# A change to a kernel

A Trainium2 kernel in Tile for eight cores. Each change is traced through the code before it is run; then its result is given, and at the end why.

## The inputs

From the reference program:

~~~python
kernel_name = 'mk_xattn_seq_d2_seqx_r4_41b850'
~~~

The reference program's inputs, by name, type and shape, before any split over the cores:

~~~text
x: bfloat16 [8, 512, 256]
ctx_1024: bfloat16 [8, 1024, 256]
L0_xattn_W_qkv: bfloat16 [768, 256]
L0_xattn_b_qkv: bfloat16 [768]
L0_xattn_W_o: bfloat16 [256, 256]
L0_xattn_b_o: bfloat16 [256]
L0_xattn_ln_gamma: bfloat16 [256]
L0_xattn_ln_beta: bfloat16 [256]
L1_xattn_Wq: bfloat16 [256, 256]
L1_xattn_bq: bfloat16 [256]
L1_xattn_Wk: bfloat16 [256, 256]
L1_xattn_bk: bfloat16 [256]
L1_xattn_Wv: bfloat16 [256, 256]
L1_xattn_bv: bfloat16 [256]
L1_xattn_Wo: bfloat16 [256, 256]
L1_xattn_bo: bfloat16 [256]
L1_xattn_ln_gamma: bfloat16 [256]
L1_xattn_ln_beta: bfloat16 [256]
~~~

## The kernel

This version passes the check below.

~~~python
import concourse.bass as bass
from concourse import mybir
BF = mybir.dt.bfloat16
F32 = mybir.dt.float32
I32 = mybir.dt.int32
ALU = mybir.AluOpType
ACTF = mybir.ActivationFunctionType
AX = mybir.AxisListType
ET = mybir.EngineType
ALL8 = ("core_a", "core_b", "hbm")
GROUPS = [list(range(8))]
TWO_ONES = 1.003662109375
def input_shard_spec():
    return {"x": (ALL8, None, None), "ctx_1024": (ALL8, None, None)}
def kernel(tc, ins, outs):
    from contextlib import ExitStack
    import struct
    nc = tc.nc
    P = 128
    NQT, NKT, QB = 4, 8, 256
    two_ones = struct.unpack("<f", struct.pack("<I", 0x3F803F80))[0]
    V, A, G, T, S = nc.vector, nc.scalar, nc.gpsimd, nc.tensor, nc.sync
    with ExitStack() as es:
        const = es.enter_context(tc.tile_pool(name="const", bufs=1))
        work = es.enter_context(tc.tile_pool(name="work", bufs=2))
        pp = es.enter_context(tc.tile_pool(name="pp", bufs=6))
        psS = es.enter_context(tc.tile_pool(name="psS", bufs=2, space=bass.MemoryType.PSUM))
        psM = es.enter_context(tc.tile_pool(name="psM", bufs=2, space=bass.MemoryType.PSUM))
        es.enter_context(tc.manual_schedule(engines={ET.PE, ET.Activation, ET.DVE, ET.SP}))
        ct = lambda shape, dt, name: const.tile(shape, dt, name=name)
        wt = lambda shape, dt, name: work.tile(shape, dt, name=name, tag=name)
        wqkv = [ct([P, 2, 256], BF, f"wqkv{i}") for i in range(3)]
        wsrc = ins["L0_xattn_W_qkv"][:, :].rearrange("(t p) c -> p t c", p=P)
        ctx = [ct([P, 4, 256], BF, f"ctx{i}") for i in range(2)]
        csrc = ins["ctx_1024"][0, :, :].rearrange("(p t) c -> p t c", p=P)
        xs = [ct([P, 2, 256], BF, f"xs{i}") for i in range(2)]
        xsrc = ins["x"][0, :, :].rearrange("(p t) c -> p t c", p=P)
        S.dma_start(out=ctx[0][:], in_=csrc[:, 0:4, :])
        A.dma_start(out=wqkv[1][:], in_=wsrc[:, 2:4, :])
        S.dma_start(out=xs[0][:], in_=xsrc[:, 0:2, :])
        A.dma_start(out=wqkv[0][:], in_=wsrc[:, 0:2, :])
        S.dma_start(out=ctx[1][:], in_=csrc[:, 4:8, :])
        A.dma_start(out=wqkv[2][:], in_=wsrc[:, 4:6, :])
        A.preload_act_table_set("natural_log_exp_and_others")
        ident = ct([P, P], BF, "ident")
        G.memset(ident[:], 1.0)
        G.affine_select(out=ident[:], in_=ident[:], compare_op=ALU.is_equal, fill=0.0, base=0,
                        pattern=[[-1, P]], channel_multiplier=1)
        u32 = lambda ap: ap.bitcast(F32)
        brow = ct([32, P], BF, "brow")
        G.memset(u32(brow[:]), 0.0)
        bqkv = ins["L0_xattn_b_qkv"]
        csplit = lambda ap: ap.rearrange("(c p) -> c p", p=P)
        def padded_bias(row, src):
            d = brow[row:row + 4, :]
            s = src.rearrange("(a j e d) -> a e j d", a=2, j=4, e=2)
            for a in range(2):
                for e in range(2):
                    r = row + 2 * a + e
                    G.dma_start(out=brow[r:r + 1, :].rearrange("o (j e d) -> o j e d", e=2, d=16)[:, :, e, :], in_=s[a:a + 1, e, :, :])
        padded_bias(0, bqkv[0:256])
        G.dma_start(out=brow[8:10, :], in_=csplit(bqkv[256:512]))
        wqT = [ct([P, 2, 2, 2, 4, 2, 16], BF, f"wqT{l}") for l in range(2)]
        G.memset(u32(wqT[0][:].rearrange("p c a e j f d -> p (c a e j f d)")), 0.0)
        vaug = [[ct([P, 16, 32], BF, f"vaug{l}_{k}") for k in range(NKT)] for l in range(2)]
        for k in range(NKT):
            G.memset(u32(vaug[0][k][:])[:, :, 8:16], two_ones)
        padded_bias(4, ins["L1_xattn_bq"][:])
        G.dma_start(out=brow[10:12, :], in_=csplit(ins["L1_xattn_bk"][:]))
        G.dma_start(out=brow[16:18, :], in_=csplit(ins["L1_xattn_ln_gamma"][:]))
        G.dma_start(out=brow[18:20, :], in_=csplit(ins["L1_xattn_ln_beta"][:]))
        G.dma_start(out=brow[20:22, :], in_=csplit(bqkv[512:768]))
        G.dma_start(out=brow[22:24, :], in_=csplit(ins["L1_xattn_bv"][:]))
        S.dma_start(out=xs[1][:], in_=xsrc[:, 2:4, :])
        wo = [ct([P, 2, 256], BF, f"wo{l}") for l in range(2)]
        S.dma_start(out=wo[0][:], in_=ins["L0_xattn_W_o"][:, :].rearrange("(t p) c -> p t c", p=P))
        w1 = {"Wo": wo[1]}
        for n in ("Wk", "Wv", "Wq"):
            w1[n] = ct([P, 2, 256], BF, "w1" + n)
        for n in ("Wk", "Wv", "Wq", "Wo"):
            S.dma_start(out=w1[n][:], in_=ins["L1_xattn_" + n][:, :].rearrange("(t p) c -> p t c", p=P))
        bc = {}
        for n, key in (("bo0", "L0_xattn_b_o"), ("g0", "L0_xattn_ln_gamma"), ("b0", "L0_xattn_ln_beta"), ("bo1", "L1_xattn_bo")):
            bc[n] = ct([P, 256], BF, "bc_" + n)
            S.dma_start(out=bc[n][:], in_=ins[key][:].partition_broadcast(P))
        ones = ct([P, P], F32, "ones")
        G.memset(ones[:], 1.0)
        G.memset(u32(wqT[1][:].rearrange("p c a e j f d -> p (c a e j f d)")), 0.0)
        wop = [ct([P, 2, 4, 4, 32], BF, f"wop{l}") for l in range(2)]
        for l in range(2):
            G.memset(u32(wop[l][:].rearrange("p o g j e -> p (o g j e)")), 0.0)
        for k in range(NKT):
            G.memset(u32(vaug[1][k][:])[:, :, 8:16], two_ones)
        biasT = ct([P, 32], F32, "biasT")
        def copy(out, in_, eng):
            A.copy(out, in_) if eng is A else eng.tensor_copy(out, in_)
        ctxT = [ct([P, 2, 512], BF, f"ctxT{i}") for i in range(2)]
        xT = [ct([P, 2, QB], BF, f"xT{i}") for i in range(2)]
        kT = [[ct([P, 1024], BF, f"kT{l}_{a}") for a in range(2)] for l in range(2)]
        qT = [[[ct([P, QB], BF, f"qT{l}_{b}_{g}") for g in range(4)] for b in range(2)] for l in range(2)]
        def mtile(n, dt):
            return psM.tile([P, n], dt, name="mt", tag="m")
        def stile(n, dt):
            return psS.tile([P, n], dt, name="st_", tag="s")
        def t_ctx(i, c, eng, alloc=mtile):
            ps = alloc(512, BF)
            for k in range(4):
                T.transpose(ps[:, k * P:(k + 1) * P], ctx[i][:, k, c * P:(c + 1) * P], ident[:])
            copy(ctxT[i][:, c, :], ps[:], eng)
        def t_x(i, eng, alloc=mtile):
            ps = alloc(512, BF)
            for c in range(2):
                for k in range(2):
                    T.transpose(ps[:, (2 * c + k) * P:(2 * c + k + 1) * P], xs[i][:, k, c * P:(c + 1) * P], ident[:])
            copy(xT[i][:].rearrange("p c q -> p (c q)"), ps[:], eng)
        def t_w(src, dst, eng, alloc=mtile):
            ps = alloc(512, BF)
            for c in range(2):
                for o in range(2):
                    T.transpose(ps[:, (2 * c + o) * P:(2 * c + o + 1) * P], src[:, o, c * P:(c + 1) * P], ident[:])
            copy(dst[:].rearrange("p c o -> p (c o)"), ps[:], eng)
        def t_wq(src, dst, engs, alloc=mtile):
            ps = alloc(512, BF)
            for c in range(2):
                for o in range(2):
                    T.transpose(ps[:, (2 * c + o) * P:(2 * c + o + 1) * P], src[:, o, c * P:(c + 1) * P], ident[:])
            v = ps[:].rearrange("p (n j e d) -> p n j e d", n=4, j=4, e=2)
            for e in range(2):
                d = dst[:].rearrange("p c a e j f d -> p (c a) e j f d")
                copy(d[:, :, e, :, e, :], v[:, :, :, e, :], engs[e])
        def evac(out, ps, scale, b, eng):
            if eng is A:
                A.activation(out, ps, ACTF.Identity, bias=b, scale=(1.0 if scale is None else scale))
            elif scale is None:
                V.tensor_scalar(out, ps, b, None, ALU.add)
            else:
                V.tensor_scalar(out, ps, scale, b, ALU.mult, ALU.add)
        def proj_k(l, a, h, w, scale, bcol, eng, alloc=mtile):
            ps = alloc(512, F32)
            for c in range(2):
                T.matmul(ps[:], w[:, c, a * P:(a + 1) * P], ctxT[h][:, c, :], start=(c == 0), stop=(c == 1))
            evac(kT[l][a][:, h * 512:(h + 1) * 512], ps[:], scale, biasT[:, bcol + a:bcol + a + 1], eng)
        def proj_q(l, b, g, srcT, scale, bcol, eng, alloc=mtile):
            ps = alloc(QB, F32)
            for c in range(2):
                T.matmul(ps[:], wqT[l][:, c, g // 2, g % 2].rearrange("p j f d -> p (j f d)"), srcT[:, c, :],
                         start=(c == 0), stop=(c == 1))
            evac(qT[l][b][g][:], ps[:], scale, biasT[:, bcol + g:bcol + g + 1], eng)
        def proj_v(l, kt, w, scale, eng, alloc=mtile):
            ps = alloc(256, F32)
            i = kt // 4
            for c in range(2):
                T.matmul(ps[:], ctxT[i][:, c, (kt % 4) * P:(kt % 4 + 1) * P], w[:, c, :], start=(c == 0), stop=(c == 1))
            o = vaug[l][kt][:, :, 0:16]
            v = ps[:].rearrange("p (h d) -> p h d", d=16)
            if scale is None:
                copy(o, v, eng)
            else:
                V.tensor_scalar(o, v, scale, None, ALU.mult)
        units = [(l, b, g, kp, j) for l in range(2) for b in range(2) for g in range(4) for kp in range(4) for j in range(4)]
        sizes = [3] * 84 + [2, 2]
        steps, p0 = [], 0
        for n in sizes:
            steps.append(list(range(p0, p0 + n)))
            p0 += n
        S_t, P_t, acc, onT = {}, {}, {}, {}
        where = {}
        def scores(s):
            st = psS.tile([P, 3, 2, QB], F32, name="st", tag="s")
            S_t[s] = st
            for kk in range(2):
                for i, u in enumerate(steps[s]):
                    l, b, g, kp, j = units[u]
                    kt = kp * 2 + kk
                    T.matmul(st[:, i, kk, :], kT[l][g // 2][32 * j:32 * j + 32, kt * P:(kt + 1) * P],
                             qT[l][b][g][32 * j:32 * j + 32, :], start=True, stop=True)
        def expo(s):
            n = len(steps[s])
            pt = pp.tile([P, 3, 2, QB], BF, name="pt", tag="pt")
            A.activation(pt[:, 0:n], S_t[s][:, 0:n], ACTF.Exp, scale=0.25)
            for i, u in enumerate(steps[s]):
                where[u] = (pt, i)
        def norm(l, b, g):
            a = acc[(l, b, g)]
            t1 = wt([P, QB // 32, 32], F32, "t1")
            V.transpose(t1[:].rearrange("p b e -> p (b e)"), a[:])
            rec = wt([P, QB // 32, 1], F32, "rec")
            V.reciprocal(rec[:], t1[:, :, 16:17])
            t2 = wt([P, QB // 32, 32], BF, "t2")
            V.tensor_tensor(t2[:], t1[:], rec[:].to_broadcast([P, QB // 32, 32]), ALU.mult)
            V.transpose(onT[(l, b)][:, g, :], t2[:].rearrange("p b e -> p (b e)"))
        def pv(us):
            fin = []
            for u in us:
                l, b, g, kp, j = units[u]
                if kp == 0 and j == 0:
                    if g == 0:
                        onT[(l, b)] = ct([P, 4, QB], BF, f"onT{l}_{b}")
                    acc[(l, b, g)] = mtile(QB, F32)
                if kp == 3 and j == 3:
                    fin.append((l, b, g))
            for kk in range(2):
                for u in us:
                    l, b, g, kp, j = units[u]
                    pt, i = where[u]
                    kt = kp * 2 + kk
                    h = (g // 2) * 8 + 2 * j + g % 2
                    T.matmul(acc[(l, b, g)][32 * j:32 * j + 32, :], vaug[l][kt][:, h, :], pt[:, i, kk, :],
                             start=(kt == 0), stop=(kt == NKT - 1))
            for f in fin:
                norm(*f)
        def out_proj(o, w, t):
            ps = mtile(256, F32)
            for g in range(4):
                T.matmul(ps[:], o[:, g, t * P:(t + 1) * P], w[:, g, :], start=(g == 0), stop=(g == 3))
            return ps
        woT = [ct([P, 4, 256], BF, f"woT{l}") for l in range(2)]
        woTp = [ct([P, 2, 256], BF, f"woTp{l}") for l in range(2)]
        bof = [ct([P, 256], F32, f"bof{l}") for l in range(2)]
        def wo_pad(l, src):
            for o in range(2):
                for a in range(2):
                    G.tensor_copy(wop[l][:, o, 2 * a:2 * a + 2, :, 0:16].rearrange("p e j d -> p j e d"),
                                  src[:, o, a * P:(a + 1) * P].rearrange("p (j e d) -> p j e d", e=2, d=16))
        def t_wo(l, gs, eng):
            ps = mtile(512, BF)
            for k, g in enumerate(gs):
                for o in range(2):
                    T.transpose(ps[:, (2 * k + o) * P:(2 * k + o + 1) * P], wop[l][:, o, g].rearrange("p j e -> p (j e)"), ident[:])
            copy(woT[l][:, gs[0]:gs[0] + 2, :].rearrange("p g o -> p (g o)"), ps[:], eng)
        bvl = [ct([P, 2, P], BF, f"bvl{l}") for l in range(2)]
        def bo_fold(l, scale, bcast):
            ps = mtile(256, F32)
            for c in range(2):
                V.tensor_copy(bvl[l][:, c, :], biasT[:, 20 + 2 * l + c:21 + 2 * l + c].to_broadcast([P, P]))
            for c in range(2):
                T.matmul(ps[:], bvl[l][:, c, :], woTp[l][:, c, :], start=(c == 0), stop=(c == 1))
            if scale is None:
                V.tensor_tensor(bof[l][:], ps[:], bcast[:], ALU.add)
            else:
                V.scalar_tensor_tensor(bof[l][:], ps[:], scale, bcast[:], ALU.mult, ALU.add)
        xb0 = [ct([P, 256], F32, f"xb0_{t}") for t in range(NQT)]
        xb1 = [ct([P, 256], F32, f"xb1_{t}") for t in range(NQT)]
        gam, tern = {}, {}
        def quant(n):
            part = ct([P, 1], F32, "part" + n)
            V.tensor_reduce(part[:], w1[n][:].rearrange("p t c -> p (t c)"), AX.X, ALU.add, apply_absolute_value=True)
            ps = mtile(1, F32)
            T.matmul(ps[:], ones[:], part[:], start=True, stop=True)
            gm = ct([P, 1], F32, "gam" + n)
            V.tensor_scalar(gm[:], ps[:], 1.0 / 65536, None, ALU.mult)
            thr = ct([P, 2], F32, "thr" + n)
            V.tensor_scalar(thr[:, 0:1], gm[:], 1e-5, 0.5, ALU.add, ALU.mult)
            V.tensor_scalar(thr[:, 1:2], gm[:], 1e-5, -0.5, ALU.add, ALU.mult)
            lt = wt([P, 2, 256], BF, "lt")
            V.tensor_scalar(lt[:], w1[n][:], thr[:, 1:2], None, ALU.is_lt)
            tr = ct([P, 2, 256], BF, "tern" + n)
            fl = lambda t: t[:].rearrange("p t c -> p (t c)")
            V.scalar_tensor_tensor(fl(tr), fl(w1[n]), thr[:, 0:1], fl(lt), ALU.is_gt, ALU.subtract)
            gam[n], tern[n] = gm, tr
        def rstd(var, name):
            v = wt([P, 2, 1], F32, name + "v")
            V.tensor_scalar(v[:], var, 1e-5, None, ALU.add)
            y = wt([P, 2, 1], F32, name + "y")
            V.tensor_scalar(y[:].bitcast(I32), v[:].bitcast(I32), -0.5, float(0x5F3759DF), ALU.mult, ALU.add)
            for _ in range(3):
                a = wt([P, 2, 1], F32, name + "a")
                V.tensor_tensor(a[:], y[:], y[:], ALU.mult)
                V.tensor_tensor(a[:], a[:], v[:], ALU.mult)
                V.tensor_scalar(a[:], a[:], -0.5, 1.5, ALU.mult, ALU.add)
                y2 = wt([P, 2, 1], F32, name + "z")
                V.tensor_tensor(y2[:], y[:], a[:], ALU.mult)
                y = y2
            return y
        mid = {}
        def mid0(b):
            o, mv, zs = onT[(0, b)], wt([P, 2, 2], F32, "mv"), []
            for tt in range(2):
                ps = out_proj(o, woT[0], tt)
                z = wt([P, 256], F32, f"z{tt}")
                V.tensor_tensor(z[:], ps[:], xb0[2 * b + tt][:], ALU.add)
                st = wt([P, 6], F32, "st6")
                V.bn_stats(st[:], z[:])
                V.bn_aggr(mv[:, tt, :], st[:])
                zs.append(z)
            r0 = rstd(mv[:, :, 1:2], "r0")
            mid[b] = (zs, mv, r0)
        def mid1(b):
            zs, mv, r0 = mid[b]
            mv1, x1s = wt([P, 2, 2], F32, "mv1"), []
            for tt in range(2):
                x1 = wt([P, 256], F32, f"x1{tt}")
                V.tensor_scalar(x1[:], zs[tt][:], mv[:, tt, 0:1], r0[:, tt, :], ALU.subtract, ALU.mult)
                V.tensor_tensor(x1[:], x1[:], bc["g0"][:], ALU.mult)
                V.tensor_tensor(x1[:], x1[:], bc["b0"][:], ALU.add)
                st = wt([P, 6], F32, "st7")
                V.bn_stats(st[:], x1[:])
                V.bn_aggr(mv1[:, tt, :], st[:])
                x1s.append(x1)
            r1 = rstd(mv1[:, :, 1:2], "r1")
            xns = []
            for tt in range(2):
                xn = wt([P, 256], BF, f"xn{tt}")
                V.tensor_scalar(xn[:], x1s[tt][:], mv1[:, tt, 0:1], r1[:, tt, :], ALU.subtract, ALU.mult)
                xns.append(xn)
                G.tensor_tensor(xb1[2 * b + tt][:], x1s[tt][:], bof[1][:], ALU.add)
            mid[b] = xns
        def mid2(b):
            xns = mid[b]
            xnT = wt([P, 2, QB], BF, "xnT")
            for c in range(2):
                ps = mtile(QB, BF)
                for tt in range(2):
                    T.transpose(ps[:, tt * P:(tt + 1) * P], xns[tt][:, c * P:(c + 1) * P], ident[:])
                V.tensor_scalar(xnT[:, c, :], ps[:], biasT[:, 16 + c:17 + c], biasT[:, 18 + c:19 + c], ALU.mult, ALU.add)
            mid[b] = xnT
        outv = outs[0][:, :, :].rearrange("r (p t) c -> p r t c", p=P)
        def finish(b):
            y = ct([P, 512], BF, f"y{b}")
            for tt in range(2):
                ps = out_proj(onT[(1, b)], woT[1], tt)
                V.scalar_tensor_tensor(y[:, tt * 256:(tt + 1) * 256], ps[:], gam["Wo"][:], xb1[2 * b + tt][:], ALU.mult, ALU.add)
            every = ct([P, 8, 512], BF, f"every{b}")
            with tc.collective(replica_groups=GROUPS, shared_outs=[every[:]], sems=1) as cc:
                (recv,) = cc.sems
                cc.remote_dma_broadcast_einops(every[:], y[:], remote_sem=recv, repeat="R p f -> S p R f")
                cc.wait_inc(recv, 16, acquire=[every[:]])
            for r0 in range(0, 8, 4):
                S.dma_start(out=outv[:, r0:r0 + 4, b * 2:b * 2 + 2, :],
                            in_=every[:, r0:r0 + 4, :].rearrange("p r (t c) -> p r t c", c=256))
        wkT = [ct([P, 2, 256], BF, f"wkT{l}") for l in range(2)]
        wvT = [ct([P, 2, 256], BF, f"wvT{l}") for l in range(2)]
        t_ctx(0, 0, V, stile)
        t_ctx(0, 1, A, stile)
        t_w(wqkv[1], wkT[0], V)
        t_x(0, A)
        bps = mtile(32, BF)
        T.transpose(bps[:], brow[:], ident[0:32, 0:32])
        V.tensor_copy(biasT[:], bps[:])
        t_wq(wqkv[0], wqT[0], [V, A])
        proj_k(0, 0, 0, wkT[0], None, 8, V, stile)
        proj_q(0, 0, 0, xT[0], None, 0, A, stile)
        scores(0)
        t_ctx(1, 0, V)
        t_ctx(1, 1, A)
        t_w(wqkv[2], wvT[0], V)
        scores(1)
        proj_k(0, 0, 1, wkT[0], None, 8, A)
        bg = {}
        def at(m, *fs):
            bg.setdefault(m, []).extend(fs)
        F = lambda f, *a: (lambda: f(*a))
        vf = lambda l, kt, w, sc: F(proj_v, l, kt, w, sc, V)
        at(0, *[vf(0, kt, wvT[0], None) for kt in range(4)], None)
        at(1, vf(0, 4, wvT[0], None), vf(0, 5, wvT[0], None), F(proj_q, 0, 0, 1, xT[0], None, 0, V), None)
        at(2, vf(0, 6, wvT[0], None), vf(0, 7, wvT[0], None), None, F(proj_q, 0, 0, 2, xT[0], None, 0, V), F(proj_k, 0, 1, 0, wkT[0], None, 8, V))
        at(3, F(proj_k, 0, 1, 1, wkT[0], None, 8, V), F(proj_q, 0, 0, 3, xT[0], None, 0, V))
        at(4, F(t_x, 1, V), F(t_w, wo[0], woTp[0], V))
        at(5, F(proj_q, 0, 1, 0, xT[1], None, 0, V), F(proj_q, 0, 1, 1, xT[1], None, 0, V), F(wo_pad, 0, wo[0]))
        at(6, F(proj_q, 0, 1, 2, xT[1], None, 0, V), F(proj_q, 0, 1, 3, xT[1], None, 0, V))
        at(7, F(t_wo, 0, [0, 1], V), F(t_wo, 0, [2, 3], V))
        def xb():
            bo_fold(0, None, bc["bo0"])
            for t in range(NQT):
                G.tensor_tensor(xb0[t][:], xs[t // 2][:, t % 2, :], bof[0][:], ALU.add)
        at(8, xb, F(quant, "Wk"))
        at(9, lambda: t_w(tern["Wk"], wkT[1], V), F(quant, "Wv"))
        at(10, lambda: t_w(tern["Wv"], wvT[1], V))
        at(11, F(quant, "Wq"))
        at(12, F(mid0, 0))
        at(13, lambda: t_wq(tern["Wq"], wqT[1], [V, V]), F(quant, "Wo"), lambda: wo_pad(1, tern["Wo"]))
        def bo1():
            t_w(tern["Wo"], woTp[1], V)
            bo_fold(1, gam["Wo"][:], bc["bo1"])
        k1 = lambda a, h: (lambda: proj_k(1, a, h, wkT[1], gam["Wk"][:], 10, V))
        v1 = lambda kt: (lambda: proj_v(1, kt, wvT[1], gam["Wv"][:], V))
        q1 = lambda b, g: (lambda: proj_q(1, b, g, mid[b], gam["Wq"][:], 4, V))
        at(14, bo1, F(mid1, 0))
        at(15, k1(0, 0), k1(0, 1))
        at(16, F(mid2, 0), v1(0))
        at(17, q1(0, 0), v1(1), v1(2))
        at(18, v1(3), v1(4), v1(5))
        at(19, v1(6), v1(7), q1(0, 1))
        at(20, k1(1, 0), k1(1, 1))
        at(21, q1(0, 2), q1(0, 3))
        at(23, F(mid0, 1))
        at(24, F(mid1, 1), F(t_wo, 1, [0, 1], V), F(t_wo, 1, [2, 3], V))
        at(26, F(mid2, 1))
        at(27, q1(1, 0), q1(1, 1))
        at(28, q1(1, 2), q1(1, 3))
        at(34, F(finish, 0))
        ns = len(steps)
        for m in range(0, ns // 2):
            expo(2 * m)
            if 2 * m + 2 < ns:
                scores(2 * m + 2)
            fs = bg.get(m, [])
            h = fs.index(None) if None in fs else (len(fs) + 1) // 2
            fs = [f for f in fs if f is not None]
            for f in fs[:h]:
                f()
            expo(2 * m + 1)
            if 2 * m + 3 < ns:
                scores(2 * m + 3)
            pv(steps[2 * m] + steps[2 * m + 1])
            for f in fs[h:]:
                f()
        finish(1)
~~~

## The check

Each version is built for the chip and then run in the instruction-level simulator with its race detector on. The run must end, and the outputs must be finite and agree with the reference within bounds. A version can fail by a data race, a semaphore race, a deadlock, NaN or inf, wrong values, a read of memory that it has not written, or a refusal by the build. The simulator fills memory that was never written with NaN and refuses most reads of bytes that still belong to an earlier tile. Tile gives a tile its slot at its first write; tiles of one tag take their slots in the order in which the code first writes them, while other ready work may be reordered; a deadlock over slots is found when the kernel is built.

## Change 1, to the kernel above

~~~diff
--- before.py
+++ after.py
@@ -9,7 +9,6 @@
 ET = mybir.EngineType
 ALL8 = ("core_a", "core_b", "hbm")
 GROUPS = [list(range(8))]
-TWO_ONES = 1.003662109375
 def input_shard_spec():
     return {"x": (ALL8, None, None), "ctx_1024": (ALL8, None, None)}
 def kernel(tc, ins, outs):
@@ -23,9 +22,10 @@
     with ExitStack() as es:
         const = es.enter_context(tc.tile_pool(name="const", bufs=1))
         work = es.enter_context(tc.tile_pool(name="work", bufs=2))
-        pp = es.enter_context(tc.tile_pool(name="pp", bufs=6))
+        pp = es.enter_context(tc.tile_pool(name="pp", bufs=12))
         psS = es.enter_context(tc.tile_pool(name="psS", bufs=2, space=bass.MemoryType.PSUM))
-        psM = es.enter_context(tc.tile_pool(name="psM", bufs=2, space=bass.MemoryType.PSUM))
+        psA = es.enter_context(tc.tile_pool(name="psA", bufs=1, space=bass.MemoryType.PSUM))
+        psM = es.enter_context(tc.tile_pool(name="psM", bufs=1, space=bass.MemoryType.PSUM))
         es.enter_context(tc.manual_schedule(engines={ET.PE, ET.Activation, ET.DVE, ET.SP}))
         ct = lambda shape, dt, name: const.tile(shape, dt, name=name)
         wt = lambda shape, dt, name: work.tile(shape, dt, name=name, tag=name)
@@ -35,43 +35,31 @@
         csrc = ins["ctx_1024"][0, :, :].rearrange("(p t) c -> p t c", p=P)
         xs = [ct([P, 2, 256], BF, f"xs{i}") for i in range(2)]
         xsrc = ins["x"][0, :, :].rearrange("(p t) c -> p t c", p=P)
+        bqkv = ins["L0_xattn_b_qkv"]
+        csplit = lambda ap: ap.rearrange("(c p) -> c p", p=P)
+        brow0 = ct([6, P], BF, "brow0")
         S.dma_start(out=ctx[0][:], in_=csrc[:, 0:4, :])
         A.dma_start(out=wqkv[1][:], in_=wsrc[:, 2:4, :])
         S.dma_start(out=xs[0][:], in_=xsrc[:, 0:2, :])
         A.dma_start(out=wqkv[0][:], in_=wsrc[:, 0:2, :])
-        S.dma_start(out=ctx[1][:], in_=csrc[:, 4:8, :])
-        A.dma_start(out=wqkv[2][:], in_=wsrc[:, 4:6, :])
+        S.dma_start(out=brow0[:], in_=csplit(bqkv[:]))
+        A.dma_start(out=ctx[1][:], in_=csrc[:, 4:8, :])
+        S.dma_start(out=wqkv[2][:], in_=wsrc[:, 4:6, :])
         A.preload_act_table_set("natural_log_exp_and_others")
+        S.dma_start(out=xs[1][:], in_=xsrc[:, 2:4, :])
+        u32 = lambda ap: ap.bitcast(F32)
         ident = ct([P, P], BF, "ident")
-        G.memset(ident[:], 1.0)
+        G.memset(u32(ident[:]), two_ones)
         G.affine_select(out=ident[:], in_=ident[:], compare_op=ALU.is_equal, fill=0.0, base=0,
                         pattern=[[-1, P]], channel_multiplier=1)
-        u32 = lambda ap: ap.bitcast(F32)
-        brow = ct([32, P], BF, "brow")
-        G.memset(u32(brow[:]), 0.0)
-        bqkv = ins["L0_xattn_b_qkv"]
-        csplit = lambda ap: ap.rearrange("(c p) -> c p", p=P)
-        def padded_bias(row, src):
-            d = brow[row:row + 4, :]
-            s = src.rearrange("(a j e d) -> a e j d", a=2, j=4, e=2)
-            for a in range(2):
-                for e in range(2):
-                    r = row + 2 * a + e
-                    G.dma_start(out=brow[r:r + 1, :].rearrange("o (j e d) -> o j e d", e=2, d=16)[:, :, e, :], in_=s[a:a + 1, e, :, :])
-        padded_bias(0, bqkv[0:256])
-        G.dma_start(out=brow[8:10, :], in_=csplit(bqkv[256:512]))
         wqT = [ct([P, 2, 2, 2, 4, 2, 16], BF, f"wqT{l}") for l in range(2)]
-        G.memset(u32(wqT[0][:].rearrange("p c a e j f d -> p (c a e j f d)")), 0.0)
+        V.memset(u32(wqT[0][:].rearrange("p c a e j f d -> p (c a e j f d)")), 0.0)
         vaug = [[ct([P, 16, 32], BF, f"vaug{l}_{k}") for k in range(NKT)] for l in range(2)]
         for k in range(NKT):
             G.memset(u32(vaug[0][k][:])[:, :, 8:16], two_ones)
-        padded_bias(4, ins["L1_xattn_bq"][:])
-        G.dma_start(out=brow[10:12, :], in_=csplit(ins["L1_xattn_bk"][:]))
-        G.dma_start(out=brow[16:18, :], in_=csplit(ins["L1_xattn_ln_gamma"][:]))
-        G.dma_start(out=brow[18:20, :], in_=csplit(ins["L1_xattn_ln_beta"][:]))
-        G.dma_start(out=brow[20:22, :], in_=csplit(bqkv[512:768]))
-        G.dma_start(out=brow[22:24, :], in_=csplit(ins["L1_xattn_bv"][:]))
-        S.dma_start(out=xs[1][:], in_=xsrc[:, 2:4, :])
+        brow1 = ct([10, P], BF, "brow1")
+        for k, n in enumerate(("bq", "bk", "ln_gamma", "ln_beta", "bv")):
+            G.dma_start(out=brow1[2 * k:2 * k + 2, :], in_=csplit(ins["L1_xattn_" + n][:]))
         wo = [ct([P, 2, 256], BF, f"wo{l}") for l in range(2)]
         S.dma_start(out=wo[0][:], in_=ins["L0_xattn_W_o"][:, :].rearrange("(t p) c -> p t c", p=P))
         w1 = {"Wo": wo[1]}
@@ -91,15 +79,33 @@
             G.memset(u32(wop[l][:].rearrange("p o g j e -> p (o g j e)")), 0.0)
         for k in range(NKT):
             G.memset(u32(vaug[1][k][:])[:, :, 8:16], two_ones)
-        biasT = ct([P, 32], F32, "biasT")
+        bT0 = ct([P, 6], F32, "bT0")
+        bT1 = ct([P, 10], F32, "bT1")
+        qb = [ct([P, 2, 2], F32, f"qb{l}") for l in range(2)]
+        emask = ct([P, 2], F32, "emask")
+        def bias_cols(l):
+            src, n, dst = ((brow0, 6, bT0), (brow1, 10, bT1))[l]
+            ps = mtile(n, BF)
+            T.transpose(ps[:], src[:], ident[0:n, 0:n])
+            V.tensor_copy(dst[:], ps[:])
+            V.tensor_tensor(qb[l][:], dst[:, 0:2].unsqueeze(2).to_broadcast([P, 2, 2]),
+                            emask[:].unsqueeze(1).to_broadcast([P, 2, 2]), ALU.mult)
         def copy(out, in_, eng):
             A.copy(out, in_) if eng is A else eng.tensor_copy(out, in_)
         ctxT = [ct([P, 2, 512], BF, f"ctxT{i}") for i in range(2)]
         xT = [ct([P, 2, QB], BF, f"xT{i}") for i in range(2)]
         kT = [[ct([P, 1024], BF, f"kT{l}_{a}") for a in range(2)] for l in range(2)]
         qT = [[[ct([P, QB], BF, f"qT{l}_{b}_{g}") for g in range(4)] for b in range(2)] for l in range(2)]
+        halves = {k: (pool.tile([P, 2, 256], F32, name="ps" + k), [0]) for k, pool in (("a", psA), ("m", psM))}
+        def half(k, n, dt):
+            t, turn = halves[k]
+            h = t[:, turn[0], :]
+            turn[0] ^= 1
+            return (h if dt == F32 else h.bitcast(dt))[:, 0:n]
         def mtile(n, dt):
-            return psM.tile([P, n], dt, name="mt", tag="m")
+            return half("m", n, dt)
+        def atile(n, dt):
+            return half("a", n, dt)
         def stile(n, dt):
             return psS.tile([P, n], dt, name="st_", tag="s")
         def t_ctx(i, c, eng, alloc=mtile):
@@ -119,15 +125,21 @@
                 for o in range(2):
                     T.transpose(ps[:, (2 * c + o) * P:(2 * c + o + 1) * P], src[:, o, c * P:(c + 1) * P], ident[:])
             copy(dst[:].rearrange("p c o -> p (c o)"), ps[:], eng)
-        def t_wq(src, dst, engs, alloc=mtile):
-            ps = alloc(512, BF)
-            for c in range(2):
-                for o in range(2):
-                    T.transpose(ps[:, (2 * c + o) * P:(2 * c + o + 1) * P], src[:, o, c * P:(c + 1) * P], ident[:])
-            v = ps[:].rearrange("p (n j e d) -> p n j e d", n=4, j=4, e=2)
+        def t_wq(src, dst, engs, halves=(0, 1), alloc=mtile):
+            n = len(halves)
+            ps = alloc(256 * n, BF)
+            for c in range(2):
+                for k, o in enumerate(halves):
+                    T.transpose(ps[:, (n * c + k) * P:(n * c + k + 1) * P], src[:, o, c * P:(c + 1) * P], ident[:])
+            v = ps[:].rearrange("p (c n j e d) -> p c n j e d", c=2, n=n, j=4, e=2)
             for e in range(2):
-                d = dst[:].rearrange("p c a e j f d -> p (c a) e j f d")
-                copy(d[:, :, e, :, e, :], v[:, :, :, e, :], engs[e])
+                for k, o in enumerate(halves):
+                    copy(dst[:, :, o, e, :, e, :], v[:, :, k, :, e, :], engs[e])
+        def t_wh(src, dst, o, eng, alloc=mtile):
+            ps = alloc(256, BF)
+            for c in range(2):
+                T.transpose(ps[:, c * P:(c + 1) * P], src[:, o, c * P:(c + 1) * P], ident[:])
+            copy(dst[:, :, o * P:(o + 1) * P], ps[:].rearrange("p (c o) -> p c o", c=2), eng)
         def evac(out, ps, scale, b, eng):
             if eng is A:
                 A.activation(out, ps, ACTF.Identity, bias=b, scale=(1.0 if scale is None else scale))
@@ -135,17 +147,18 @@
                 V.tensor_scalar(out, ps, b, None, ALU.add)
             else:
                 V.tensor_scalar(out, ps, scale, b, ALU.mult, ALU.add)
-        def proj_k(l, a, h, w, scale, bcol, eng, alloc=mtile):
-            ps = alloc(512, F32)
-            for c in range(2):
-                T.matmul(ps[:], w[:, c, a * P:(a + 1) * P], ctxT[h][:, c, :], start=(c == 0), stop=(c == 1))
-            evac(kT[l][a][:, h * 512:(h + 1) * 512], ps[:], scale, biasT[:, bcol + a:bcol + a + 1], eng)
-        def proj_q(l, b, g, srcT, scale, bcol, eng, alloc=mtile):
+        def proj_k(l, a, lo, n, w, scale, eng, alloc=mtile):
+            ps = alloc(n, F32)
+            h, r = lo // 512, lo % 512
+            for c in range(2):
+                T.matmul(ps[:], w[:, c, a * P:(a + 1) * P], ctxT[h][:, c, r:r + n], start=(c == 0), stop=(c == 1))
+            evac(kT[l][a][:, lo:lo + n], ps[:], scale, (bT0, bT1)[l][:, 2 + a:3 + a], eng)
+        def proj_q(l, b, g, srcT, scale, eng, alloc=mtile):
             ps = alloc(QB, F32)
             for c in range(2):
                 T.matmul(ps[:], wqT[l][:, c, g // 2, g % 2].rearrange("p j f d -> p (j f d)"), srcT[:, c, :],
                          start=(c == 0), stop=(c == 1))
-            evac(qT[l][b][g][:], ps[:], scale, biasT[:, bcol + g:bcol + g + 1], eng)
+            evac(qT[l][b][g][:], ps[:], scale, qb[l][:, g // 2, g % 2:g % 2 + 1], eng)
         def proj_v(l, kt, w, scale, eng, alloc=mtile):
             ps = alloc(256, F32)
             i = kt // 4
@@ -157,7 +170,11 @@
                 copy(o, v, eng)
             else:
                 V.tensor_scalar(o, v, scale, None, ALU.mult)
-        units = [(l, b, g, kp, j) for l in range(2) for b in range(2) for g in range(4) for kp in range(4) for j in range(4)]
+        plain = [(g, kp) for g in range(4) for kp in range(4)]
+        first = [(g, kp) for h in range(2) for g in range(2) for kp in (2 * h, 2 * h + 1)] + plain[8:]
+        units = [(l, b, g, kp, j) for l in range(2) for b in range(2) for g, kp in (plain if l or b else first) for j in range(4)]
+        pvord = list(range(0, 8)) + list(range(16, 24)) + list(range(8, 16)) + list(range(24, len(units)))
+        stepof = {}
         sizes = [3] * 84 + [2, 2]
         steps, p0 = [], 0
         for n in sizes:
@@ -194,13 +211,14 @@
             for u in us:
                 l, b, g, kp, j = units[u]
                 if kp == 0 and j == 0:
-                    if g == 0:
+                    if (l, b) not in onT:
                         onT[(l, b)] = ct([P, 4, QB], BF, f"onT{l}_{b}")
-                    acc[(l, b, g)] = mtile(QB, F32)
+                    acc[(l, b, g)] = atile(QB, F32)
                 if kp == 3 and j == 3:
                     fin.append((l, b, g))
-            for kk in range(2):
-                for u in us:
+            todo = [(gr, kk, u) for gr in sorted({units[u][:3] for u in us}) for kk in range(2) for u in us if units[u][:3] == gr]
+            if True:
+                for _, kk, u in todo:
                     l, b, g, kp, j = units[u]
                     pt, i = where[u]
                     kt = kp * 2 + kk
@@ -232,7 +250,7 @@
         def bo_fold(l, scale, bcast):
             ps = mtile(256, F32)
             for c in range(2):
-                V.tensor_copy(bvl[l][:, c, :], biasT[:, 20 + 2 * l + c:21 + 2 * l + c].to_broadcast([P, P]))
+                V.tensor_copy(bvl[l][:, c, :], (bT0[:, 4 + c:5 + c], bT1[:, 8 + c:9 + c])[l].to_broadcast([P, P]))
             for c in range(2):
                 T.matmul(ps[:], bvl[l][:, c, :], woTp[l][:, c, :], start=(c == 0), stop=(c == 1))
             if scale is None:
@@ -242,22 +260,27 @@
         xb0 = [ct([P, 256], F32, f"xb0_{t}") for t in range(NQT)]
         xb1 = [ct([P, 256], F32, f"xb1_{t}") for t in range(NQT)]
         gam, tern = {}, {}
-        def quant(n):
-            part = ct([P, 1], F32, "part" + n)
-            V.tensor_reduce(part[:], w1[n][:].rearrange("p t c -> p (t c)"), AX.X, ALU.add, apply_absolute_value=True)
-            ps = mtile(1, F32)
+        QN = ("Wk", "Wv", "Wq", "Wo")
+        part, gm = ct([P, 4], F32, "part"), ct([P, 4], F32, "gm")
+        thr = ct([P, 2, 4], F32, "thr")
+        def quant_sum(i):
+            V.tensor_reduce(part[:, i:i + 1], w1[QN[i]][:].rearrange("p t c -> p (t c)"), AX.X, ALU.add, apply_absolute_value=True)
+        def quant_thr():
+            ps = mtile(4, F32)
             T.matmul(ps[:], ones[:], part[:], start=True, stop=True)
-            gm = ct([P, 1], F32, "gam" + n)
             V.tensor_scalar(gm[:], ps[:], 1.0 / 65536, None, ALU.mult)
-            thr = ct([P, 2], F32, "thr" + n)
-            V.tensor_scalar(thr[:, 0:1], gm[:], 1e-5, 0.5, ALU.add, ALU.mult)
-            V.tensor_scalar(thr[:, 1:2], gm[:], 1e-5, -0.5, ALU.add, ALU.mult)
+            V.tensor_scalar(thr[:, 0, :], gm[:], 1e-5, 0.5, ALU.add, ALU.mult)
+            V.tensor_scalar(thr[:, 1, :], gm[:], 1e-5, -0.5, ALU.add, ALU.mult)
+            for i, n in enumerate(QN):
+                gam[n] = gm[:, i:i + 1]
+        def quant(i):
+            n = QN[i]
             lt = wt([P, 2, 256], BF, "lt")
-            V.tensor_scalar(lt[:], w1[n][:], thr[:, 1:2], None, ALU.is_lt)
+            V.tensor_scalar(lt[:], w1[n][:], thr[:, 1, i:i + 1], None, ALU.is_lt)
             tr = ct([P, 2, 256], BF, "tern" + n)
             fl = lambda t: t[:].rearrange("p t c -> p (t c)")
-            V.scalar_tensor_tensor(fl(tr), fl(w1[n]), thr[:, 0:1], fl(lt), ALU.is_gt, ALU.subtract)
-            gam[n], tern[n] = gm, tr
+            V.scalar_tensor_tensor(fl(tr), fl(w1[n]), thr[:, 0, i:i + 1], fl(lt), ALU.is_gt, ALU.subtract)
+            tern[n] = tr
         def rstd(var, name):
             v = wt([P, 2, 1], F32, name + "v")
             V.tensor_scalar(v[:], var, 1e-5, None, ALU.add)
@@ -273,18 +296,19 @@
                 y = y2
             return y
         mid = {}
-        def mid0(b):
-            o, mv, zs = onT[(0, b)], wt([P, 2, 2], F32, "mv"), []
-            for tt in range(2):
-                ps = out_proj(o, woT[0], tt)
-                z = wt([P, 256], F32, f"z{tt}")
-                V.tensor_tensor(z[:], ps[:], xb0[2 * b + tt][:], ALU.add)
-                st = wt([P, 6], F32, "st6")
-                V.bn_stats(st[:], z[:])
-                V.bn_aggr(mv[:, tt, :], st[:])
-                zs.append(z)
-            r0 = rstd(mv[:, :, 1:2], "r0")
-            mid[b] = (zs, mv, r0)
+        def mid0(b, tt):
+            if tt == 0:
+                mid[b] = ([], wt([P, 2, 2], F32, "mv"), None)
+            zs, mv, _ = mid[b]
+            ps = out_proj(onT[(0, b)], woT[0], tt)
+            z = wt([P, 256], F32, f"z{tt}")
+            V.tensor_tensor(z[:], ps[:], xb0[2 * b + tt][:], ALU.add)
+            st = wt([P, 6], F32, "st6")
+            V.bn_stats(st[:], z[:])
+            V.bn_aggr(mv[:, tt, :], st[:])
+            zs.append(z)
+            if tt == 1:
+                mid[b] = (zs, mv, rstd(mv[:, :, 1:2], "r0"))
         def mid1(b):
             zs, mv, r0 = mid[b]
             mv1, x1s = wt([P, 2, 2], F32, "mv1"), []
@@ -312,7 +336,7 @@
                 ps = mtile(QB, BF)
                 for tt in range(2):
                     T.transpose(ps[:, tt * P:(tt + 1) * P], xns[tt][:, c * P:(c + 1) * P], ident[:])
-                V.tensor_scalar(xnT[:, c, :], ps[:], biasT[:, 16 + c:17 + c], biasT[:, 18 + c:19 + c], ALU.mult, ALU.add)
+                V.tensor_scalar(xnT[:, c, :], ps[:], bT1[:, 4 + c:5 + c], bT1[:, 6 + c:7 + c], ALU.mult, ALU.add)
             mid[b] = xnT
         outv = outs[0][:, :, :].rearrange("r (p t) c -> p r t c", p=P)
         def finish(b):
@@ -330,79 +354,100 @@
                             in_=every[:, r0:r0 + 4, :].rearrange("p r (t c) -> p r t c", c=256))
         wkT = [ct([P, 2, 256], BF, f"wkT{l}") for l in range(2)]
         wvT = [ct([P, 2, 256], BF, f"wvT{l}") for l in range(2)]
+        V.tensor_reduce(emask[:], ident[:].rearrange("p (j e d) -> p e j d", j=4, e=2), AX.XY, ALU.add)
         t_ctx(0, 0, V, stile)
-        t_ctx(0, 1, A, stile)
-        t_w(wqkv[1], wkT[0], V)
-        t_x(0, A)
-        bps = mtile(32, BF)
-        T.transpose(bps[:], brow[:], ident[0:32, 0:32])
-        V.tensor_copy(biasT[:], bps[:])
-        t_wq(wqkv[0], wqT[0], [V, A])
-        proj_k(0, 0, 0, wkT[0], None, 8, V, stile)
-        proj_q(0, 0, 0, xT[0], None, 0, A, stile)
+        t_ctx(0, 1, A, mtile)
+        t_wh(wqkv[1], wkT[0], 0, V, mtile)
+        t_x(0, A, atile)
+        t_wq(wqkv[0], wqT[0], [V, A], (0,), atile)
+        bias_cols(0)
+        proj_k(0, 0, 0, 512, wkT[0], None, A, stile)
+        proj_q(0, 0, 0, xT[0], None, V, mtile)
         scores(0)
-        t_ctx(1, 0, V)
-        t_ctx(1, 1, A)
-        t_w(wqkv[2], wvT[0], V)
+        proj_q(0, 0, 1, xT[0], None, V, mtile)
         scores(1)
-        proj_k(0, 0, 1, wkT[0], None, 8, A)
-        bg = {}
-        def at(m, *fs):
-            bg.setdefault(m, []).extend(fs)
         F = lambda f, *a: (lambda: f(*a))
-        vf = lambda l, kt, w, sc: F(proj_v, l, kt, w, sc, V)
-        at(0, *[vf(0, kt, wvT[0], None) for kt in range(4)], None)
-        at(1, vf(0, 4, wvT[0], None), vf(0, 5, wvT[0], None), F(proj_q, 0, 0, 1, xT[0], None, 0, V), None)
-        at(2, vf(0, 6, wvT[0], None), vf(0, 7, wvT[0], None), None, F(proj_q, 0, 0, 2, xT[0], None, 0, V), F(proj_k, 0, 1, 0, wkT[0], None, 8, V))
-        at(3, F(proj_k, 0, 1, 1, wkT[0], None, 8, V), F(proj_q, 0, 0, 3, xT[0], None, 0, V))
-        at(4, F(t_x, 1, V), F(t_w, wo[0], woTp[0], V))
-        at(5, F(proj_q, 0, 1, 0, xT[1], None, 0, V), F(proj_q, 0, 1, 1, xT[1], None, 0, V), F(wo_pad, 0, wo[0]))
-        at(6, F(proj_q, 0, 1, 2, xT[1], None, 0, V), F(proj_q, 0, 1, 3, xT[1], None, 0, V))
-        at(7, F(t_wo, 0, [0, 1], V), F(t_wo, 0, [2, 3], V))
+        v0 = lambda kt: F(proj_v, 0, kt, wvT[0], None, V)
+        k0 = lambda a, lo: F(proj_k, 0, a, lo, 256, wkT[0], None, V)
+        q0 = lambda b, g: F(proj_q, 0, b, g, xT[b], None, V)
+        k1 = lambda a, lo: (lambda: proj_k(1, a, lo, 256, wkT[1], gam["Wk"][:], V))
+        v1 = lambda kt: (lambda: proj_v(1, kt, wvT[1], gam["Wv"][:], V))
+        q1 = lambda b, g: (lambda: proj_q(1, b, g, mid[b], gam["Wq"][:], V))
+        pvq = [pvord[i:i + 6] for i in range(0, len(pvord), 6)]
+        now = [0]
+        def pv_next():
+            if pvq and all(u in where for u in pvq[0]):
+                pv(pvq.pop(0))
         def xb():
             bo_fold(0, None, bc["bo0"])
             for t in range(NQT):
                 G.tensor_tensor(xb0[t][:], xs[t // 2][:, t % 2, :], bof[0][:], ALU.add)
-        at(8, xb, F(quant, "Wk"))
-        at(9, lambda: t_w(tern["Wk"], wkT[1], V), F(quant, "Wv"))
-        at(10, lambda: t_w(tern["Wv"], wvT[1], V))
-        at(11, F(quant, "Wq"))
-        at(12, F(mid0, 0))
-        at(13, lambda: t_wq(tern["Wq"], wqT[1], [V, V]), F(quant, "Wo"), lambda: wo_pad(1, tern["Wo"]))
+        wo_pad(0, wo[0])
+        bg = {
+            0: [F(t_ctx, 1, 0, V), F(t_ctx, 1, 1, V)],
+            1: [k0(0, 512), k0(0, 768)],
+            2: [F(t_w, wqkv[2], wvT[0], V), v0(0), v0(1)],
+            3: [v0(2), v0(3)],
+            4: [pv_next, v0(4)],
+            5: [v0(5), v0(6), v0(7)],
+            6: [F(t_wh, wqkv[1], wkT[0], 1, V), k0(1, 0)],
+            7: [F(t_wq, wqkv[0], wqT[0], [V, V], (1,)), k0(1, 256), q0(0, 2)],
+            8: [pv_next, q0(0, 3)],
+            9: [pv_next, k0(1, 512)],
+            10: [pv_next, k0(1, 768)],
+            11: [pv_next, F(t_x, 1, V)],
+            12: [pv_next],
+        }
+        nop = lambda: None
+        late = [q0(1, 0), F(bias_cols, 1), q0(1, 1), F(quant_sum, 0), F(t_w, wo[0], woTp[0], V), q0(1, 2), F(quant_sum, 1), q0(1, 3),
+                F(t_wo, 0, [0, 1], V), F(quant_sum, 2), F(t_wo, 0, [2, 3], V), F(quant_sum, 3), xb, quant_thr, F(quant, 0), F(quant, 1),
+                F(quant, 2), lambda: t_w(tern["Wk"], wkT[1], V), lambda: t_w(tern["Wv"], wvT[1], V)]
+        s = 13
+        while late:
+            bg[s] = []
+            for _ in range(2 if s % 2 == 0 else 1):
+                if late:
+                    bg[s].append(late.pop(0))
+            s += 1
+        for s in range(13, 90, 2):
+            bg.setdefault(s, []).insert(0, pv_next)
+        def at(m, *fs):
+            bg.setdefault(m, []).extend(fs)
         def bo1():
             t_w(tern["Wo"], woTp[1], V)
             bo_fold(1, gam["Wo"][:], bc["bo1"])
-        k1 = lambda a, h: (lambda: proj_k(1, a, h, wkT[1], gam["Wk"][:], 10, V))
-        v1 = lambda kt: (lambda: proj_v(1, kt, wvT[1], gam["Wv"][:], V))
-        q1 = lambda b, g: (lambda: proj_q(1, b, g, mid[b], gam["Wq"][:], 4, V))
-        at(14, bo1, F(mid1, 0))
-        at(15, k1(0, 0), k1(0, 1))
-        at(16, F(mid2, 0), v1(0))
-        at(17, q1(0, 0), v1(1), v1(2))
-        at(18, v1(3), v1(4), v1(5))
-        at(19, v1(6), v1(7), q1(0, 1))
-        at(20, k1(1, 0), k1(1, 1))
-        at(21, q1(0, 2), q1(0, 3))
-        at(23, F(mid0, 1))
-        at(24, F(mid1, 1), F(t_wo, 1, [0, 1], V), F(t_wo, 1, [2, 3], V))
-        at(26, F(mid2, 1))
-        at(27, q1(1, 0), q1(1, 1))
-        at(28, q1(1, 2), q1(1, 3))
-        at(34, F(finish, 0))
+        at(24, F(mid0, 0, 0))
+        at(25, F(mid0, 0, 1))
+        at(25, F(quant, 3), lambda: wo_pad(1, tern["Wo"]))
+        at(27, bo1)
+        at(27, k1(0, 0), lambda: t_wq(tern["Wq"], wqT[1], [V, V]))
+        at(28, F(mid1, 0), k1(0, 256))
+        at(31, k1(0, 512), k1(0, 768))
+        at(34, F(mid2, 0))
+        at(35, q1(0, 0), v1(0))
+        at(36, v1(1))
+        at(37, v1(2), v1(3))
+        at(38, q1(0, 1))
+        at(39, v1(4), v1(5))
+        at(40, v1(6))
+        at(41, v1(7))
+        at(42, k1(1, 0))
+        at(43, k1(1, 256), k1(1, 512))
+        at(44, k1(1, 768))
+        at(45, q1(0, 2), q1(0, 3))
+        at(47, F(mid0, 1, 0), F(mid0, 1, 1))
+        at(49, F(mid1, 1), F(t_wo, 1, [0, 1], V), F(t_wo, 1, [2, 3], V))
+        at(55, F(mid2, 1))
+        at(57, q1(1, 0), q1(1, 1))
+        at(59, q1(1, 2), q1(1, 3))
+        at(68, F(finish, 0))
         ns = len(steps)
-        for m in range(0, ns // 2):
-            expo(2 * m)
-            if 2 * m + 2 < ns:
-                scores(2 * m + 2)
-            fs = bg.get(m, [])
-            h = fs.index(None) if None in fs else (len(fs) + 1) // 2
-            fs = [f for f in fs if f is not None]
-            for f in fs[:h]:
+        for s in range(ns):
+            expo(s)
+            if s + 2 < ns:
+                scores(s + 2)
+            for f in bg.get(s, []):
                 f()
-            expo(2 * m + 1)
-            if 2 * m + 3 < ns:
-                scores(2 * m + 3)
-            pv(steps[2 * m] + steps[2 * m + 1])
-            for f in fs[h:]:
-                f()
+        while pvq:
+            pv_next()
         finish(1)
~~~

### Trace

1. The diff, hunk by hunk.
- `TWO_ONES` goes (unused). `pp` bufs 6→12. `psM` bufs 2→1, new `psA` bufs=1.
- DMAs are redistributed. `brow` becomes `brow0` [6,P] and `brow1` [10,P]. `ident` is memset as fp32 words. The `wqT[0]` memset moves to V.
- `biasT` becomes `bT0`, `bT1` and `qb`, filled by `bias_cols`, and `emask`.
- `halves`, `half`, `atile`: one PSUM tile per pool, used as two 1 KiB halves.
- `t_wq` takes halves; `t_wh` is new; `proj_k` takes `lo, n`; `proj_q` reads `qb`.
- `units` is reordered for l=b=0; `pvord` is new; `acc` moves to `atile`; `pv` sorts by group.
- `quant` splits into sum, thr and ternary; `mid0` splits by `tt`.
- A new prologue, `bg` keyed by step, and a new main loop.

2. PSUM space. `psS` tile is 3·2·256·4 = 6144 B, 3 banks, times 2 = 6. `psa` and `psm` are [P,2,256] F32 = 2048 B, one bank each. The total is 8 of 8 banks. `alloc(512, F32)` would not fit a half; its one remaining use, `proj_k(0, 0, 0, 512, ...)`, passes `stile`. Every `mtile` request is at most 256 F32 or 512 BF, 1024 B.

3. SBUF space. Const tiles come to about 116 KB (vaug 16384, every 16384, kT, qT and onT 8192 each, the rest smaller). `pp` is 12·3072 = 36864 B, and `work` under 20 KB. About 175 KB stays well below the 208 KiB in the Trainium skill's SBUF page.

4. Does a `start=True` in one half destroy a sum open in the other? The skill's PSUM page says `first_mm` clears the bits of the whole bank over the written quadrants, but not the data. In bank m every helper issues its c or g loop without another helper between its matmuls, and PE is in manual order, so no group is open at the next start.

5. Bank a holds `acc`, which spans several `pv` calls. `first` makes units 0-7 = g0 kp0,1; 8-15 = g1 kp0,1; 16-23 = g0 kp2,3; 24-31 = g1 kp2,3. Scores are interleaved, which would put two open sums in one bank. `pvord` is 0-7, 16-23, 8-15, 24...: g0 is whole before g1. Batch 2 is [20,21,22,23,8,9]; `todo` sorts by group, so kt 6 and 7 of g0 for j 0-3 precede the g1 kt=0 start. Batch 5 is 30-35: g1 j2,3 end, then g2 starts. Later batches have the same form. Within a group each j has its own quadrant, and kt=0 is its first matmul: batch 0 runs kk=0 kp0 j0-3, kp1 j0,1, then kk=1. The sum is intact.

6. `norm(g0)` is traced after g1's first matmuls. Its half still has its data, since only bits were cleared. g2 reuses that half after the transpose read, which is traced earlier; the overlap orders it.

7. Two engines in one bank: A's evacuation of `t_x` (half 0 of a) against PE writing `t_wq` into half 1, and V against A reading. Halves are slices of one tile, and Tile serializes same-bank pairs of engines within one tensor. Closed, at a cost of time. All waits follow traced order, so no cycle arises.

8. Bits left by `atile` transposes: `t_x` and `t_wq` finish in the prologue; acc's first matmul in each quadrant has start.

9. Operand timing for scores, `scores(s+2)` being issued before `bg[s]`. Step 5 (units 15-17) reads kT columns from 512, issued at s=3; `k0(0, 512)` and `k0(0, 768)` are at 1. Step 10 includes unit 32 (g2), issued at s=8; `k0(1, 0)` at 6, `q0(0, 2)` at 7. kp1 columns 256 come at 7. Step 13 (kp2) is issued at 11; `k0(1, 512)` at 9. Step 14 (kp3) at 12; at 10. Step 16 (g3) at 14; `q0(0, 3)` at 8. Step 21 (b=1) at 19; `q0(1, 0)` is `late` item 0 at 13, the others by 18, after `t_x(1)` at 11. Step 42 (l=1) at 40; `q1(0, 0)` at 35, k1 a=0 by 31. Step 53 at 51; k1 a=1 by 44. Step 64 at 62; `q1(1, ·)` by 59. All precede.

10. PV timing. Batch 0 at s=4 needs v kt 0-3, made at 2 and 3 after `t_w(wqkv[2]...)`. Batch 1 at s=8 = [6,7,16..19] needs step 6 and kt up to 5; v0 5-7 are at 5. Batch k≥6 runs at s=2k+1 with units up to 6k+5, just exponentiated. Batch 42 (252-255) runs at s=85, so the tail loop finds nothing. Layer 1 batch 21 is at 43; `v1` ends at 41.

11. `pp` slots: expo(12) takes pt0's slot, read by batch 0 at s=4; pt2 (units 6,7,8) has its last read at s=9, before expo(14). Afterwards the lag is two steps. No slot waits on a later instruction.

12. Bias. The old padding placed b[a·128+p] where the e bit of p equals the row's e. `emask` sums `ident` over j and d, giving 1 where p's e bit is e; `qb` multiplies column a by it. `proj_q` reads `g // 2, g % 2`, matching `wqT`. brow0 rows are q 0,1, k 2,3, v 4,5; brow1 bq, bk, gamma 4,5, beta 6,7, bv 8,9. The reads 2+a, 4+c, 6+c and 8+c match. The transposes give even counts 6 and 10 at aligned starts, as the PSUM page wants for 2-byte elements. All rows are DMA-written.

13. `t_wq`: column (n·c+k)·P matches `p (c n j e d)`; the destination slice is [P,2,4,16] on both sides. `t_wh` fills half 0 before `proj_k` a=0 and half 1 at s=6 before a=1. V zeroes all of wqT[0] first. The parameter `halves` shadows the dict only inside `t_wq`; `half` keeps its own closure.

14. Quant: sums at 15, 17, 19, 20; `quant_thr` at 22 reads four written columns; quant 0-3 run at 22, 23, 24, 25; `t_w` Wk at 24, Wv at 25, Wo in `bo1` at 27, before `mid1` at 28 reads `bof[1]`. `bias_cols(1)` is at 14. `mid0(0,·)` at 24 follows norm g3 in batch 10 at s=21 and `xb` at 21. `mid0(1)` at 47 follows batch 21. `finish(0)` at 68 follows batch 31 at 63.

15. Weighing: the riskiest access is the two sums sharing bank a; `pvord` with the sort in `todo` keeps one open at a time. No fault was found on any schedule. What remains is a possible builder objection to sharing or bitcasting the halves. The forecast is a pass.

Verdict before the run: it passes the check (chance of passing: 83 in 100).

### Result

The version passed the check.

## Why change 1 passed

A near version read memory that it had not written, or went out of bounds:

~~~text
concourse.bass_interp.WorkerFailure: Worker process crashed during simulation: 1 (exit code 1), 2 (exit code 1), 3 (exit code 1), 4 (exit code 1), 5 (exit code 1), 6 (exit code 1), 7 (exit code 1), 8 (exit code 1)
Worker 1 raised RuntimeError: Attempt to read data for sbuf tensor bof1_236 (id: 80) accessed memory that's uninitialized
(The other workers' errors are in this exception's `raised`, and on stderr.)
~~~

From that version to this one (the hunks that bear on the fault; 3 others are left out):

~~~diff
--- before.py
+++ after.py
@@ -411,9 +419,9 @@
         at(24, F(mid0, 0, 0))
         at(25, F(mid0, 0, 1))
+        at(25, F(quant, 3), lambda: wo_pad(1, tern["Wo"]))
+        at(27, bo1)
         at(27, k1(0, 0), lambda: t_wq(tern["Wq"], wqT[1], [V, V]))
         at(28, F(mid1, 0), k1(0, 256))
-        at(29, F(quant, "Wo"), lambda: wo_pad(1, tern["Wo"]))
         at(31, k1(0, 512), k1(0, 768))
-        at(33, bo1)
         at(34, F(mid2, 0))
         at(35, q1(0, 0), v1(0))
~~~

The place that could most easily have broken is `mid1(0)`, which runs at step 28 and issues `G.tensor_tensor(xb1[2 * b + tt][:], x1s[tt][:], bof[1][:], ALU.add)`. The only writer of `bof[1]` is `bo_fold(1, ...)` inside `bo1`. This version has `at(27, bo1)`, one step earlier. `bo1` in turn needs `tern["Wo"]` from `F(quant, 3)` at 25 and `gam["Wo"]` from `quant_thr` at 22, and both precede it.

The near version had `at(33, bo1)` and `at(29, F(quant, "Wo"), ...)`, with `F(mid1, 0)` still at 28. Its message names `bof1_236` as uninitialized, which fits the Pool add at step 28 reading bytes that only step 33 writes. The message does not name the instruction, but no other printed line reads `bof[1]`.

The deciding rule comes from the code and the message. Dependencies follow the order in which the code issues instructions, so a read issued before its only write has nothing to wait for.

The original kernel was protected by `at(14, bo1, F(mid1, 0))`, which lists the writer first.

The other risk, two open sums in bank a, is closed by `pvord` and the sort in `todo`.

On a chip. No chip run of this version is shown, and a pass in the simulator leaves that open.

The trace in hindsight. Step 14 decided the point that the near version broke: "`bo1` at 27, before `mid1` at 28 reads `bof[1]`". Step 5 closed the shared bank correctly.

Step 11 is false in "Afterwards the lag is two steps": from batch 6 on, units 6k to 6k+5 come from steps 2k and 2k+1 and are read at 2k+1, a lag of at most one step. The conclusion on slots stands.

Step 15 names the shared bank alone as riskiest, while the order in step 14 is what failed next door. The pass settles its doubt about the builder accepting shared and bitcast halves.

To carry over. When helpers are moved between numbered steps of a hand-written schedule, list for each buffer the step of its only writer and the step of its first reader, including operands used deep inside another helper such as `bof[1]` in `mid1`.
